# Single-head attention, layer norms and a sparse feed-forward layer choosing tokens

A Trainium2 kernel in raw Bass for eight cores, and a series of changes to it. Each change is traced through the code, then its result is given.

Each core folds the query and key weights into one product and the value and output weights into another, both held as bf16 in `arenaA`, and fills `vw` with the projected values. A loop over 64 half-rows of scores (32 token tiles, two key halves) computes a softmax per half, transposes it by DMA, and merges both halves with the residual and a layer norm. The controller logits then pick one token in each group of 16 for every expert, and matmuls gather, transform and scatter those tokens before a second layer norm writes `y`. Five queues are built in Python as lists of waits and operations; `Line.mark` counts compute completions and `dma` counts 16 for each transfer on its channel. The lists `bank_free`, `fed` and the `*_tok` tables carry these counts, and a token that is `None` adds no wait.

## The inputs

The reference program's inputs, by name, type and shape, before any split over the cores:

~~~text
L0_attn_x: float32 [8, 4096, 1024]
L0_attn_W_qkv: float32 [1024, 3072]
L0_attn_b_qkv: float32 [3072]
L0_attn_W_out: float32 [1024, 1024]
L0_attn_b_out: float32 [1024]
L0_ffn_controller: float32 [1024, 16, 4]
L0_ffn_f1: float32 [1024, 16, 4, 64]
L0_ffn_f2: float32 [16, 4, 64, 1024]
L0_ffn_bias: float32 [16, 4, 64]
~~~

## The kernel

This version passes the check below.

~~~python
import numpy as np
import ml_dtypes
from contextlib import ExitStack
import concourse.bass as bass
import concourse.mybir as mybir
from concourse.bass_utils import run_bass_kernel_spmd
F32 = mybir.dt.float32
BF16 = mybir.dt.bfloat16
AF = mybir.ActivationFunctionType
ALU = mybir.AluOpType
AX = mybir.AxisListType
S = 4096
D = 1024
NC = 8
ES = 64
FW = 64
G = S // 16
NT = S // 128
NH = 2 * NT
SCALE = 1.0 / 32.0
class Line:
    def __init__(self, sem):
        self.sem = sem
        self.n = 0
        self.ops = []
        self.passed = {}
    def wait(self, *tokens):
        for t in tokens:
            if t is not None and t[1] > self.passed.get(t[0], 0):
                self.passed[t[0]] = t[1]
                self.ops.append(("wait", t[0], t[1]))
    def do(self, fn):
        self.ops.append(("do", fn, None))
    def mark(self, fn):
        self.n += 1
        self.ops.append(("mark", fn, self.sem))
        return (self.sem, self.n)
def build_nc():
    nc = bass.Bass("TRN2", target_bir_lowering=False)
    def din(name, shape, dt=F32):
        return nc.dram_tensor(name, shape, dt, kind="ExternalInput").ap()
    x_d = din("x", [S, D])
    xt_d = din("xt", [D, S])
    wqt_d = din("wqt", [D, D])
    wkt_d = din("wkt", [D, D])
    wvt_d = din("wvt", [D, D])
    wo_d = din("wo", [D, D])
    bcol_d = din("bcol", [128, 24])
    bout_d = din("bout_t", [128, D])
    ctrl_d = din("ctrl", [128, NC * 128])
    f1_d = din("f1", [32 * 128, 1024])
    f2_d = din("f2", [ES * FW, D])
    fbias_d = din("fbias_t", [128, 32])
    tie_d = din("tie", [128, 136])
    glmask_d = din("glmask", [128, 8])
    ident_d = din("ident", [128, 128], BF16)
    y_d = nc.dram_tensor("y", [S, D], F32, kind="ExternalOutput").ap()
    hsp_d = nc.dram_tensor("hsp", [S, D], BF16, kind="Internal").ap()
    f1b_d = nc.dram_tensor("f1b", [32 * 128, 1024], BF16, kind="Internal").ap()
    f2b_d = nc.dram_tensor("f2b", [ES * FW, D], BF16, kind="Internal").ap()
    stack = ExitStack()
    def sb(name, shape, dt):
        return stack.enter_context(nc.sbuf_tensor(name, shape, dt))
    A = sb("arenaA", [128, 32768], BF16)
    B = sb("xT", [128, 32768], BF16)
    V = sb("vw", [128, 32768], BF16)
    WC = sb("wcrow", [128, 1024], F32)
    PC = sb("permC", [128, S], BF16)
    CB = sb("ctrlb", [128, NC * 128], BF16)
    IDT = sb("identb", [128, 128], BF16)
    FBT = sb("fbias", [128, 32], F32)
    GLM = sb("glm", [128, 8], F32)
    BC = sb("bcols", [128, 24], F32)
    BCB = sb("bcolsb", [128, 24], BF16)
    UB = sb("ubias", [128, 8], F32)
    SM = sb("small", [128, 64], F32)
    BN = sb("bnbuf", [128, 160], F32)
    PS = stack.enter_context(nc.psum_tensor("ps", [128, 4096], F32))
    def bank(i):
        return PS[:, i * 512:(i + 1) * 512]
    WV, WO, W2, AM = 0, 8192, 16384, 24576
    QP, P, PT, XR, HB, HT, RT = 0, 4096, 6144, 10240, 16384, 18432, 20480
    XRF = A[:, XR:XR + 6144].bitcast(F32)
    LGF = A[:, RT:RT + 544].bitcast(F32)
    LG = LGF[:, 0:128]
    TIE = LGF[:, 128:256]
    PEN = LGF[:, 256:264]
    GMX = LGF[:, 264:272]
    SCR = A[:, RT + 544:RT + 1568]
    PTM = A[:, 22528:24576]
    WQ, WK, STG = 0, 8192, 16384
    STF = V[:, STG:STG + 16384].bitcast(F32)
    CO = PC[:, 0:2048].bitcast(F32)
    EPS = SM[:, 0:1]
    T, VE, C, GP, SP = Line("sT"), Line("sV"), Line("sC"), Line("sG"), Line("sS")
    chans = {}
    def dma(q, chan, dst, src, **kw):
        chans[chan] = chans.get(chan, 0) + 16
        q.ops.append(("dma", lambda e, d=dst, s=src, k=kw: e.dma_start(d, s, **k), chan))
        return (chan, chans[chan])
    def mm(out, lhsT, rhs, first, last, mark=False, **kw):
        fn = lambda e, o=out, l=lhsT, r=rhs, a=first, z=last, k=kw: e.matmul(o, l, r, start=a, stop=z, **k)
        if mark:
            return T.mark(fn)
        T.do(fn)
    def tpose(out, src, ident):
        return T.mark(lambda e, o=out, s=src, i=ident: e.transpose(o, s, i))
    def act(out, src, func, **kw):
        return C.mark(lambda e, o=out, s=src, f=func, k=kw: e.activation(o, s, f, **k))
    def ve(method, *a, **kw):
        return VE.mark(lambda e, m=method, a=a, k=kw: m(e, *a, **k))
    copy = lambda e, *a, **k: e.tensor_copy(*a, **k)
    tt = lambda e, *a, **k: e.tensor_tensor(*a, **k)
    ts = lambda e, *a, **k: e.tensor_scalar(*a, **k)
    stt = lambda e, *a, **k: e.scalar_tensor_tensor(*a, **k)
    rmax = lambda e, *a, **k: e.reduce_max(*a, **k)
    recip = lambda e, *a, **k: e.reciprocal(*a, **k)
    bns = lambda e, *a, **k: e.bn_stats(*a, **k)
    bna = lambda e, *a, **k: e.bn_aggr(*a, **k)
    mset = lambda e, *a, **k: e.memset(*a, **k)
    d_bc = dma(C, "bc", BC[:], bcol_d)
    d_id = dma(C, "id", IDT[:], ident_d)
    d_bo = dma(C, "bo", WC[:], bout_d)
    d_fb = dma(C, "fb", FBT[:], fbias_d)
    d_gl = dma(C, "gl", GLM[:], glmask_d)
    d_cb = dma(GP, "cb", CB[:], ctrl_d)
    t_eps = ve(mset, EPS, 1e-5)
    VE.wait(d_bc)
    t_bcb = ve(copy, BCB[:], BC[:])
    feeds = []
    for d in range(NC):
        feeds.append((wkt_d[d * 128:(d + 1) * 128, :], V[:, WK + d * 1024:WK + (d + 1) * 1024]))
        feeds.append((wqt_d[d * 128:(d + 1) * 128, :], V[:, WQ + d * 1024:WQ + (d + 1) * 1024]))
    for d in range(NC):
        feeds.append((wvt_d[d * 128:(d + 1) * 128, :], A[:, WV + d * 1024:WV + (d + 1) * 1024]))
        feeds.append((wo_d[d * 128:(d + 1) * 128, :], A[:, WO + d * 1024:WO + (d + 1) * 1024]))
    for b in range(4):
        for c in range(NC):
            feeds.append((xt_d[c * 128:(c + 1) * 128, b * 1024:(b + 1) * 1024],
                          B[:, c * S + b * 1024:c * S + (b + 1) * 1024]))
    fed = [None] * len(feeds)
    def feed(j):
        src, dst = feeds[j]
        slot = STF[:, (j % 8) * 1024:(j % 8 + 1) * 1024]
        if j >= 8:
            SP.wait(fed[j - 8])
        landed = dma(SP, "st%d" % (j % 8), slot, src)
        if j % 2 == 0:
            VE.wait(landed)
            fed[j] = ve(copy, dst, slot)
        else:
            C.wait(landed)
            fed[j] = act(dst, slot, AF.Identity)
    bank_free = [None] * 8
    def product(dst, left, right, first_feed, part):
        for d in range(NC):
            T.wait(fed[first_feed + 2 * d], fed[first_feed + 2 * d + 1])
            for r in range(4):
                for h in range(2):
                    bk = r * 2 + h
                    if d == 0:
                        T.wait(bank_free[bk])
                    row = part * 4 + r
                    done = mm(bank(bk), left(d)[:, row * 128:(row + 1) * 128],
                              right(d)[:, h * 512:(h + 1) * 512], d == 0, d == NC - 1, mark=True)
                    if d == NC - 1:
                        out = A[:, dst + row * 1024 + h * 512:dst + row * 1024 + (h + 1) * 512]
                        yield bk, done, out
    def evacuate(triples):
        toks = []
        for n, (bk, done, out) in enumerate(triples):
            if n % 2 == 0:
                VE.wait(done)
                bank_free[bk] = ve(copy, out, bank(bk))
            else:
                C.wait(done)
                bank_free[bk] = act(out, bank(bk), AF.Identity)
            toks.append(bank_free[bk])
        return toks
    wk = lambda d: V[:, WK + d * 1024:WK + (d + 1) * 1024]
    wq = lambda d: V[:, WQ + d * 1024:WQ + (d + 1) * 1024]
    wv = lambda d: A[:, WV + d * 1024:WV + (d + 1) * 1024]
    wo = lambda d: A[:, WO + d * 1024:WO + (d + 1) * 1024]
    for j in range(16):
        feed(j)
    am_done = evacuate(list(product(AM, wq, wk, 0, 0)))
    for j in range(16, 24):
        feed(j)
    am_done += evacuate(list(product(AM, wq, wk, 0, 1)))
    for j in range(24, 32):
        feed(j)
    T.wait(t_bcb, bank_free[0], bank_free[1], bank_free[2])
    for m in range(NC):
        for d in range(NC):
            t_u = mm(bank(0)[:, m:m + 1], wk(d)[:, m * 128:(m + 1) * 128], BCB[:, d:d + 1],
                     d == 0, d == NC - 1, mark=(d == NC - 1))
    for h in range(2):
        for d in range(NC):
            t_wc = mm(bank(1 + h), BCB[:, 8 + d:9 + d].broadcast_to([128, 128]),
                      wq(d)[:, h * 512:(h + 1) * 512], d == 0, d == NC - 1, mark=(d == NC - 1))
    T.wait(bank_free[3], bank_free[4], fed[17], fed[19], fed[21], fed[23], fed[25], fed[27], fed[29], fed[31])
    for h in range(2):
        for d in range(NC):
            t_co = mm(bank(3 + h), BCB[:, 16 + d:17 + d].broadcast_to([128, 128]),
                      wo(d)[:, h * 512:(h + 1) * 512], d == 0, d == NC - 1, mark=(d == NC - 1))
    VE.wait(t_u)
    t_ub = ve(copy, UB[:], bank(0)[:, 0:8])
    VE.wait(t_co, d_bo)
    t_co2 = ve(tt, CO, PS[:, 3 * 512:5 * 512], WC[:], ALU.add)
    VE.wait(t_wc, t_co2)
    t_wcs = ve(copy, WC[:], PS[:, 512:3 * 512])
    bank_free[0], bank_free[1], bank_free[2] = t_ub, t_wcs, t_wcs
    bank_free[3], bank_free[4] = t_co2, t_co2
    w2_done = evacuate(list(product(W2, wv, wo, 16, 0)))
    for j in range(32, 40):
        feed(j)
    w2_done += evacuate(list(product(W2, wv, wo, 16, 1)))
    for j in range(40, 48):
        feed(j)
    T.wait(*w2_done)
    for t in range(NT):
        if t % 8 == 0:
            b = t // 8
            T.wait(*[fed[32 + b * 8 + c] for c in range(NC)])
            if b in (1, 2):
                for j in range(40 + b * 8, 48 + b * 8):
                    feed(j)
        if t == 16:
            VE.wait(*fed)
        for h in range(2):
            bk = (t * 2 + h) % 8
            T.wait(bank_free[bk])
            for c in range(NC):
                done = mm(bank(bk), B[:, c * S + t * 128:c * S + (t + 1) * 128],
                          A[:, W2 + c * 1024 + h * 512:W2 + c * 1024 + (h + 1) * 512],
                          c == 0, c == NC - 1, mark=(c == NC - 1))
            VE.wait(done)
            bank_free[bk] = ve(tt, V[:, t * 1024 + h * 512:t * 1024 + (h + 1) * 512],
                               bank(bk), CO[:, h * 512:(h + 1) * 512], ALU.add)
    v_done = t_co_used = bank_free[7]
    v_T = done
    cast_tok = [None, None]
    casts = [0]
    def cast_piece(n):
        if n < 32:
            cast_tok[0] = dma(GP, "fc1", f1b_d[n * 128:(n + 1) * 128, :], f1_d[n * 128:(n + 1) * 128, :])
        else:
            m = n - 32
            cast_tok[1] = dma(GP, "fc2", f2b_d[m * 128:(m + 1) * 128, :], f2_d[m * 128:(m + 1) * 128, :])
    XV = lambda i: XRF[:, (i % 3) * 1024:(i % 3 + 1) * 1024]
    HV = lambda i: A[:, HB + (i % 2) * 1024:HB + (i % 2 + 1) * 1024]
    HTV = lambda i: A[:, HT + (i % 2) * 1024:HT + (i % 2 + 1) * 1024]
    def sm(i, k, n=1):
        o = 4 + (i % 2) * 28 + k
        return SM[:, o:o + n]
    x_land = [None] * NT
    xr_free = [None] * NT
    c_tok = [None] * NT
    mx_tok = {}
    nb_tok = {}
    ex_tok = {}
    pt_tok = {}
    ct_tok = {}
    fac_tok = [None] * NT
    w_tok = [None] * NT
    m1_tok = [None] * NT
    m2_tok = [None] * NT
    agg_tok = [None] * NT
    rs_tok = [None] * NT
    h_tok = [None] * NT
    ht_tok = [None] * NT
    hst_tok = [None] * NT
    lgm_tok = [None] * NT
    lg_tok = [None] * NT
    prm_tok = [None] * NT
    ptr_tok = [None] * NT
    ptm_tok = [None] * NT
    d_tie = [None]
    def load_x(i):
        if i < NT:
            SP.wait(xr_free[i - 3] if i >= 3 else v_T)
            x_land[i] = dma(SP, "xr%d" % (i % 3), XV(i), x_d[i * 128:(i + 1) * 128, :])
    q_done = [None]
    def q_block(b):
        for m in range(NC):
            bk = m % 4
            T.wait(bank_free[bk])
            for c in range(NC):
                done = mm(bank(bk), A[:, AM + c * 1024 + m * 128:AM + c * 1024 + (m + 1) * 128],
                          B[:, c * S + b * 512:c * S + (b + 1) * 512], c == 0, c == NC - 1, mark=(c == NC - 1))
            q_done[0] = done
            C.wait(done)
            bank_free[bk] = act(A[:, QP + m * 512:QP + (m + 1) * 512], bank(bk), AF.Identity, bias=UB[:, m:m + 1])
        return bank_free[3]
    def scores(n):
        i, h = n // 2, n % 2
        for kb in range(4):
            T.wait(bank_free[kb])
            for c in range(NC):
                done = mm(bank(kb), A[:, QP + c * 512 + (i % 4) * 128:QP + c * 512 + (i % 4 + 1) * 128],
                          B[:, c * S + h * 2048 + kb * 512:c * S + h * 2048 + (kb + 1) * 512],
                          c == 0, c == NC - 1, mark=(c == NC - 1))
            mx_tok[n, kb] = done
    def maximum(n, kb):
        VE.wait(mx_tok[n, kb])
        mx_tok[n, kb] = ve(rmax, sm(n // 2, kb), bank(kb), AX.X)
    def row_const(i):
        VE.wait(x_land[i], t_wcs, c_tok[i - 1] if i >= 1 else None)
        c_tok[i] = ve(stt, SCR, XV(i), 1.0, WC[:], ALU.mult, ALU.mult, accum_out=sm(i, 5))
    def half_bias(n):
        i, h = n // 2, n % 2
        VE.wait(mx_tok[n, 3], ex_tok.get((n - 1, 1)))
        t = ve(rmax, sm(i, 4), sm(i, 0, 4), AX.X)
        VE.wait(t)
        t = ve(tt, sm(i, 6 + h), sm(i, 4), sm(i, 5), ALU.add)
        VE.wait(t)
        nb_tok[n] = ve(ts, sm(i, 8), sm(i, 6 + h), sm(i, 5), -SCALE, ALU.subtract, ALU.mult)
    def exponent(n):
        i, h = n // 2, n % 2
        C.wait(nb_tok[n])
        for p in range(2):
            C.wait(pt_tok.get((n - 1, p)))
            ex_tok[n, p] = act(A[:, P + p * 1024:P + (p + 1) * 1024], PS[:, p * 1024:(p + 1) * 1024], AF.Exp,
                               bias=sm(i, 8), scale=SCALE, accum_out=sm(i, 10 + 2 * h + p))
            bank_free[2 * p] = bank_free[2 * p + 1] = ex_tok[n, p]
    def turn(n):
        for p in range(2):
            SP.wait(ex_tok[n, p], ct_tok.get(n - 2))
            dst = A[:, PT + (n % 2) * 2048 + p * 1024:PT + (n % 2) * 2048 + (p + 1) * 1024].rearrange(
                "p (c r) -> p c r", c=8)
            pt_tok[n, p] = dma(SP, "pt%d" % ((n % 2) * 2 + p), dst, A[:, P + p * 1024:P + (p + 1) * 1024],
                               transpose=True)
    def context(n):
        i, h = n // 2, n % 2
        for kt in range(16):
            if kt % 8 == 0:
                T.wait(pt_tok[n, kt // 8])
            for v in range(2):
                bk = 4 + 2 * h + v
                if kt == 0:
                    T.wait(bank_free[bk])
                done = mm(bank(bk), A[:, PT + (n % 2) * 2048 + kt * 128:PT + (n % 2) * 2048 + (kt + 1) * 128],
                          V[:, (h * 16 + kt) * 1024 + v * 512:(h * 16 + kt) * 1024 + (v + 1) * 512],
                          kt == 0, kt == 15, mark=(kt == 15))
        ct_tok[n] = done
    def weights_of(i):
        VE.wait(nb_tok[2 * i], nb_tok[2 * i + 1])
        t = ve(tt, sm(i, 14), sm(i, 6), sm(i, 7), ALU.max)
        VE.wait(t)
        t = ve(ts, sm(i, 15), sm(i, 14), -SCALE, None, ALU.mult)
        C.wait(t)
        t = act(sm(i, 16, 2), sm(i, 6, 2), AF.Exp, bias=sm(i, 15), scale=SCALE)
        VE.wait(t, ex_tok[2 * i + 1, 1])
        t = ve(tt, sm(i, 18, 2), sm(i, 10, 4).rearrange("p (h t) -> p h t", t=2)[:, :, 0],
               sm(i, 10, 4).rearrange("p (h t) -> p h t", t=2)[:, :, 1], ALU.add)
        VE.wait(t)
        t = ve(tt, sm(i, 18, 2), sm(i, 18, 2), sm(i, 16, 2), ALU.mult)
        VE.wait(t)
        t = ve(tt, sm(i, 20), sm(i, 18), sm(i, 19), ALU.add)
        VE.wait(t)
        t = ve(recip, sm(i, 21), sm(i, 20))
        VE.wait(t)
        w_tok[i] = ve(ts, sm(i, 22, 2), sm(i, 16, 2), sm(i, 21), None, ALU.mult)
    def merge1(i):
        VE.wait(ct_tok[2 * i], w_tok[i], x_land[i])
        m1_tok[i] = ve(stt, XV(i), PS[:, 4 * 512:6 * 512], sm(i, 22), XV(i), ALU.mult, ALU.add)
        bank_free[4] = bank_free[5] = m1_tok[i]
    def merge2(i):
        VE.wait(ct_tok[2 * i + 1], m1_tok[i])
        m2_tok[i] = ve(stt, XV(i), PS[:, 6 * 512:8 * 512], sm(i, 23), XV(i), ALU.mult, ALU.add)
        bank_free[6] = bank_free[7] = m2_tok[i]
    def stats(i):
        VE.wait(m2_tok[i])
        o = (i % 2) * 16
        ve(bns, BN[:, o:o + 6], XV(i)[:, 0:512])
        t = ve(bns, BN[:, o + 6:o + 12], XV(i)[:, 512:1024])
        VE.wait(t)
        agg_tok[i] = ve(bna, BN[:, o + 12:o + 14], BN[:, o:o + 12])
    def rstd(i):
        o = (i % 2) * 16
        C.wait(agg_tok[i], t_eps)
        t = act(BN[:, o + 14:o + 15], BN[:, o + 13:o + 14], AF.Ln, bias=EPS)
        C.wait(t)
        rs_tok[i] = act(BN[:, o + 14:o + 15], BN[:, o + 14:o + 15], AF.Exp, scale=-0.5)
    def normal(i):
        o = (i % 2) * 16
        VE.wait(rs_tok[i], hst_tok[i - 2] if i >= 2 else None, ht_tok[i - 2] if i >= 2 else None)
        h_tok[i] = ve(ts, HV(i), XV(i), BN[:, o + 12:o + 13], BN[:, o + 14:o + 15], ALU.subtract, ALU.mult)
        xr_free[i] = h_tok[i]
    def store_h(i):
        GP.wait(h_tok[i])
        hst_tok[i] = dma(GP, "h%d" % (i % 2), hsp_d[i * 128:(i + 1) * 128, :], HV(i))
        SP.wait(h_tok[i], lgm_tok[i - 2] if i >= 2 else None)
        ht_tok[i] = dma(SP, "ht%d" % (i % 2), HTV(i).rearrange("p (c r) -> p c r", c=8), HV(i), transpose=True)
    def chosen_bank(i):
        return (3, 3) if i == NT - 1 else (6, 4)
    def logits(i):
        bk = chosen_bank(i)[0]
        T.wait(ht_tok[i], bank_free[bk], d_cb)
        for c in range(NC):
            done = mm(bank(bk)[:, 0:128], CB[:, c * 128:(c + 1) * 128], HTV(i)[:, c * 128:(c + 1) * 128],
                      c == 0, c == NC - 1, mark=(c == NC - 1))
        lgm_tok[i] = done
    def choose(i):
        bk = chosen_bank(i)[0]
        VE.wait(lgm_tok[i], d_tie[0])
        t = ve(tt, LG, bank(bk)[:, 0:128], TIE, ALU.add)
        bank_free[bk] = t
        VE.wait(t)
        l3 = LG.rearrange("p (g t) -> p g t", t=16)
        t = ve(rmax, GMX, l3, AX.X)
        VE.wait(t)
        t = ve(tt, GMX, GMX, PEN, ALU.add)
        VE.wait(t, t_co_used)
        prm_tok[i] = ve(tt, PC[:, i * 128:(i + 1) * 128].rearrange("p (g t) -> p g t", t=16), l3,
                        GMX.unsqueeze(2).broadcast_to([128, 8, 16]), ALU.is_equal)
    def turn_perm(i):
        bk = chosen_bank(i)[1]
        T.wait(prm_tok[i], bank_free[bk], d_id)
        ptr_tok[i] = tpose(bank(bk)[:, 0:64].bitcast(BF16), PC[:, i * 128:(i + 1) * 128], IDT[:])
    def keep_perm(i):
        VE.wait(ptr_tok[i])
        bk = chosen_bank(i)[1]
        v = bank(bk)[:, 0:64].bitcast(BF16).rearrange("p (q g e) -> p q e g", q=2, g=2)
        ptm_tok[i] = ve(rmax, PTM[:, i * 64:(i + 1) * 64].rearrange("p (q e) -> p q e", q=2), v, AX.X)
        bank_free[bk] = ptm_tok[i]
    SEL, INN, PB, F1S = 0, 8192, (24576, 16384), 28672
    INP, YS = (0, 16384), 24576
    YF = A[:, YS:YS + 8192].bitcast(F32)
    ST, MV, RS, SH = 32, 128, 144, 152
    hl_tok = {}
    pb_tok = {}
    g_tok = {}
    sel_tok = {}
    f1_ld = [None] * 32
    f1_tok = {}
    f2_ld = []
    in_tok = {}
    s_tok = {}
    inp_tok = {}
    sw_tok = [None] * 16
    co_tok = [None] * 64
    hr_ld = [None] * 64
    st_tok = [None] * 64
    ag_tok = [None] * NT
    ln2_tok = [None] * 8
    sh_tok = [None] * 8
    po_tok = [None] * 64
    y_dma = [None] * 64
    am_free = [None]
    def load_h(k, lo, hi, half):
        SP.wait(mx_tok[NH - 1, 3], pt_tok[NH - 1, 0], pt_tok[NH - 1, 1], *[hst_tok[t] for t in range(lo, hi)])
        cols = slice(half * 512, half * 512 + 512)
        tok = dma(SP, "hl%d" % (k + 10 * half),
                  B[:, lo * 1024:hi * 1024].rearrange("p (t d) -> p t d", d=1024)[:, :, cols],
                  hsp_d[lo * 128:hi * 128, :].rearrange("(t p) d -> p t d", p=128)[:, :, cols])
        for t in range(lo, hi):
            hl_tok[t, half] = tok
    h_parts = [(g, 4 * g, 4 * g + 4) for g in range(7)] + [(7, 28, 30), (8, 30, 31), (9, 31, 32)]
    def choices(ec, b):
        GP.wait(*[ptm_tok[t] for t in range(b * 8, b * 8 + 8)])
        GP.wait(d_gl, am_free[0])
        if ec == 1:
            GP.wait(hst_tok[NT - 1], hst_tok[NT - 2], ht_tok[NT - 1], ht_tok[NT - 2], lgm_tok[NT - 1])
        if ec >= 2:
            GP.wait(g_tok[(ec - 2) * 8 + 7, 2 * b + 1])
        o = PB[ec % 2] + b * 1024
        dst = A[:, o:o + 1024].rearrange("p (t g e i) -> p t g e i", t=8, g=2, e=16)
        src = PTM[:, b * 512:(b + 1) * 512].rearrange("p (t e) -> p t e", t=8)[:, :, ec * 16:(ec + 1) * 16]
        for g in range(2):
            pb_tok[ec, b] = GP.mark(lambda e, d=dst[:, :, g], s=src, g=g: e.tensor_tensor(
                d, s.unsqueeze(3).broadcast_to([128, 8, 16, 4]),
                GLM[:, g * 4:(g + 1) * 4].unsqueeze(1).unsqueeze(1).broadcast_to([128, 8, 16, 4]), ALU.mult))
    def gather(u, b, q):
        ec, c = u // 8, u % 8
        bk = b % 4 if u >= 3 or b >= 6 else b % 3
        T.wait(bank_free[bk], pb_tok[ec, b // 2])
        for k in range(4):
            t = b * 4 + k
            T.wait(hl_tok[t, c // 4])
            o = PB[ec % 2] + t * 128
            done = mm(bank(bk)[:, k * 128:(k + 1) * 128],
                      B[:, t * 1024 + c * 128:t * 1024 + (c + 1) * 128], A[:, o:o + 128],
                      k == 0, k == 3, mark=(k == 3))
        g_tok[u, b] = done
        src = bank(bk).rearrange("p (t x i) -> p x t i", t=4, i=4)
        o = SEL + (u % 2) * 4096
        dst = A[:, o:o + 4096].rearrange("p (x b t i) -> p x b t i", x=32, b=8, i=4)[:, :, b]
        q.wait(done, f1_tok.get((u - 2, b >= 6)))
        if q is C:
            tok = act(dst, src, AF.Identity)
        else:
            tok = ve(copy, dst, src)
        bank_free[bk] = tok
        sel_tok[u, b] = tok
    def load_f1(u):
        SP.wait(am_free[0], cast_tok[0], f1_tok.get((u - 4, True)))
        o = F1S + (u % 4) * 1024
        f1_ld[u] = dma(SP, "f1%d" % (u % 4), A[:, o:o + 1024], f1b_d[u * 128:(u + 1) * 128, :])
    def product1(u, parts=(0, 1)):
        ec, c = u // 8, u % 8
        lo, hi = (0 if 0 in parts else 96), (128 if 1 in parts else 96)
        T.wait(f1_ld[u], *[sel_tok[u, b] for b in range(lo // 16, hi // 16)])
        o = F1S + (u % 4) * 1024
        sel = A[:, SEL + (u % 2) * 4096:SEL + (u % 2 + 1) * 4096].rearrange("p (g e n) -> p g e n", g=2, e=16)
        for pl in range(8):
            if c == 0 and pl % 2 == 0:
                T.wait(bank_free[4 + pl // 2])
            out = PS[:, 2048 + pl * 256:2048 + (pl + 1) * 256].rearrange("p (g n) -> p g n", g=2)
            for r in range(2):
                pos = 4 * (pl // 2) + 2 * r + pl % 2
                done = mm(out[64 * r:64 * r + 64, :, lo:hi], A[:, o + (pl * 2 + r) * 64:o + (pl * 2 + r + 1) * 64],
                          sel[:, :, pos, lo:hi], c == 0 and pl % 2 == 0 and lo == 0, c == 7 and pl % 2 == 1,
                          mark=(pl == 7 and r == 1))
        for k in parts:
            f1_tok[u, k == 1] = done
    def rectify(ec):
        for pl in range(8):
            pr = ec * 8 + pl
            q = C if (pl // 2) % 2 == 0 else VE
            q.wait(f1_tok[ec * 8 + 7, True], d_fb)
            src = PS[:, 2048 + pl * 256:2048 + (pl + 1) * 256].rearrange("p (g b i) -> p g b i", g=2, b=4)
            dst = A[:, INN + pr * 256:INN + (pr + 1) * 256].rearrange("p (b g i) -> p g b i", g=2, b=4)
            if q is C:
                tok = act(dst, src, AF.Relu, bias=FBT[:, pr:pr + 1])
            else:
                tok = ve(ts, dst, src, FBT[:, pr:pr + 1], 0.0, ALU.add, ALU.max)
            in_tok[pr] = tok
            bank_free[4 + pl // 2] = tok
    def load_f2(k):
        SP.wait(ct_tok[NH - 1], cast_tok[1])
        f2_ld.append(dma(SP, "f2%d" % k, V[:, k * 4096:(k + 1) * 4096].rearrange("p (r d) -> p r d", d=1024),
                         f2b_d[k * 512:(k + 1) * 512, :].rearrange("(r p) d -> p r d", p=128)))
    def product2(j, k):
        if j > 15:
            return
        b, dq, b0 = j // 4, j % 4, (k % 2) * 2
        T.wait(bank_free[b0], bank_free[b0 + 1])
        for m in range(2):
            for h in range(2):
                for r in range(2):
                    pr = h * 16 + 2 * k + m
                    T.wait(f2_ld[pr // 4], in_tok[pr])
                    lo, hi = 64 * r, 64 * r + 64
                    done = mm(PS[64 * h:64 * h + 64, (b0 + r) * 512 + m * 256:(b0 + r) * 512 + (m + 1) * 256],
                              A[lo:hi, INN + pr * 256 + b * 64:INN + pr * 256 + (b + 1) * 64],
                              V[lo:hi, pr * 1024 + dq * 256:pr * 1024 + (dq + 1) * 256],
                              m == 0, m == 1, mark=(m == 1 and h == 1 and r == 1))
        s_tok[j, k] = done
    def product2_out(j, k, q):
        b0 = (k % 2) * 2
        src = PS[:, b0 * 512:b0 * 512 + 1024].rearrange("p (e d w) -> p d e w", e=4, w=2)
        o = INP[j % 2]
        dst = A[:, o:o + 8192].rearrange("p (d e w) -> p d e w", e=32, w=2)[:, :, 4 * k:4 * k + 4]
        q.wait(s_tok[j, k], sw_tok[j - 2] if j >= 2 else None, f1_tok[31, True], g_tok[31, 7])
        if q is C:
            tok = act(dst, src, AF.Identity)
        else:
            tok = ve(copy, dst, src)
        bank_free[b0] = bank_free[b0 + 1] = tok
        inp_tok[j, k] = tok
    def swap(j):
        VE.wait(*[inp_tok[j, k] for k in range(8)])
        VE.wait(g_tok[31, 7], co_tok[(j // 2 - 2) * 8 + 7] if j >= 4 else None)
        o, half = INP[j % 2], j // 2 % 2
        src = A[:, o:o + 8192].bitcast(F32).rearrange("p (d g w) -> p d g w", g=16, w=2)
        dst = B[:, half * 16384:(half + 1) * 16384].bitcast(F32).rearrange("p (g d w) -> p d g w", g=16, w=2)
        sw_tok[j] = ve(lambda e, *a: e.transpose(*a), dst[:, (j % 2) * 128:(j % 2 + 1) * 128], src)
    def place(m):
        s, i = m // 8, m % 8
        return s // 2, i, s % 2, s // 2 * 8 + i
    def hrv(m):
        return CB[:, (m % 2) * 512:(m % 2 + 1) * 512]
    def load_hr(m):
        b, i, half, t = place(m)
        SP.wait(lgm_tok[NT - 1], co_tok[m - 2] if m >= 2 else None)
        hr_ld[m] = dma(SP, "hr%d" % (m % 2), hrv(m), hsp_d[t * 128:(t + 1) * 128, half * 512:(half + 1) * 512])
    def combine(m):
        b, i, half, t = place(m)
        bk = 4 + m % 4
        T.wait(bank_free[bk], hr_ld[m], sw_tok[m // 8 * 2], sw_tok[m // 8 * 2 + 1])
        mm(bank(bk), IDT[:], hrv(m), True, False)
        vals = B[:, half * 16384:(half + 1) * 16384].rearrange("p (g d k w) -> p g d k w", g=16, k=2, w=2)
        for k in range(4):
            done = mm(bank(bk)[32 * k:32 * k + 32, :], PC[:, t * 128 + k * 32:t * 128 + (k + 1) * 32],
                      vals[:, 2 * i + k // 2, :, k % 2], False, True, mark=(k == 3), tile_position=(0, 32 * k))
        co_tok[m] = done
        if m + 2 < 64:
            load_hr(m + 2)
    def stats2(m):
        b, i, half, t = place(m)
        o = ST + i * 12 + half * 6
        VE.wait(co_tok[m], ag_tok[t - 8] if t >= 8 else None)
        st_tok[m] = ve(bns, BN[:, o:o + 6], bank(4 + m % 4))
        if half:
            VE.wait(st_tok[m], st_tok[m - 8], po_tok[m - 16] if m >= 16 else None, first_tok[m - 16] if m >= 16 else None)
            ag_tok[t] = ve(bna, BN[:, MV + i * 2:MV + i * 2 + 2], BN[:, ST + i * 12:ST + i * 12 + 12])
    def rstd2(g):
        b, q = g // 2, g % 2
        C.wait(*[ag_tok[b * 8 + q * 4 + i] for i in range(4)])
        C.wait(*[po_tok[max((b - 1) * 16 + 8 + q * 4 + i, 0)] for i in range(4)])
        if b:
            C.wait(*[first_tok[(b - 1) * 16 + 8 + q * 4 + i] for i in range(4)])
        rs = BN[:, RS + q * 4:RS + q * 4 + 4]
        var = BN[:, MV:MV + 16].rearrange("p (i w) -> p i w", w=2)[:, q * 4:q * 4 + 4, 1]
        k = act(rs, var, AF.Ln, bias=EPS)
        C.wait(k)
        ln2_tok[g] = act(rs, rs, AF.Exp, scale=-0.5)
    def shift2(g):
        b, q = g // 2, g % 2
        mean = BN[:, MV:MV + 16].rearrange("p (i w) -> p i w", w=2)[:, q * 4:q * 4 + 4, 0]
        VE.wait(ln2_tok[g])
        sh_tok[g] = ve(stt, BN[:, SH + q * 4:SH + q * 4 + 4], mean, -1.0, BN[:, RS + q * 4:RS + q * 4 + 4],
                       ALU.mult, ALU.mult)
    first_tok = [None] * 64
    def finish2(m):
        b, i, half, t = place(m)
        first = YF[:, i * 512:(i + 1) * 512]
        bk = 4 + m % 4
        if not half:
            C.wait(st_tok[m], y_dma[m - 16] if m >= 16 else f1_tok[31, True])
            po_tok[m] = act(first, bank(bk), AF.Identity)
        else:
            second = WC[:, (m % 2) * 512:(m % 2 + 1) * 512]
            o = MV + i * 2
            C.wait(sh_tok[t // 4], y_dma[last_second[m % 2]] if last_second[m % 2] else c_tok[NT - 1])
            last_second[m % 2] = m
            po_tok[m] = act(second, bank(bk), AF.Identity, scale=BN[:, RS + i:RS + i + 1], bias=BN[:, SH + i:SH + i + 1])
            SP.wait(po_tok[m])
            y_dma[m] = dma(SP, "yb%d" % (m % 2), y_d[t * 128:(t + 1) * 128, 512:1024], second)
            VE.wait(sh_tok[t // 4], po_tok[m - 8])
            first_tok[m] = ve(ts, first, first, BN[:, o:o + 1], BN[:, RS + i:RS + i + 1], ALU.subtract, ALU.mult)
            GP.wait(first_tok[m])
            y_dma[m - 8] = dma(GP, "ya%d" % i, y_d[t * 128:(t + 1) * 128, 0:512], first)
        bank_free[bk] = po_tok[m]
    last_second = [None, None]
    SP.wait(v_T)
    d_tie[0] = dma(SP, "tie", LGF[:, 128:264], tie_d)
    for i in range(3):
        load_x(i)
    T.wait(t_ub, v_done)
    q_block(0)
    row_const(0)
    T.wait(bank_free[3])
    scores(0)
    for kb in range(4):
        maximum(0, kb)
    half_bias(0)
    exponent(0)
    turn(0)
    for n in range(NH + 2):
        e = n + 1
        if e < NH:
            if e % 8 == 0:
                T.wait(q_block(e // 8))
                am_free[0] = q_done[0]
            scores(e)
        first = n >= 1 and n % 2 == 1 and (n - 1) // 2 < NT
        second = n >= 2 and n % 2 == 0 and (n - 2) // 2 < NT
        if first:
            merge1((n - 1) // 2)
        if second:
            merge2((n - 2) // 2)
        if e < NH:
            maximum(e, 0)
        if second:
            stats((n - 2) // 2)
            rstd((n - 2) // 2)
        if e < NH:
            maximum(e, 1)
        if n >= 3 and n % 2 == 1:
            choose((n - 3) // 2)
        if n >= 4 and n % 2 == 0:
            keep_perm((n - 4) // 2)
        if second:
            normal((n - 2) // 2)
            store_h((n - 2) // 2)
            load_x((n - 2) // 2 + 3)
        if e < NH:
            maximum(e, 2)
            maximum(e, 3)
            if e % 2 == 0:
                row_const(e // 2)
            half_bias(e)
            exponent(e)
            if e % 2 == 1:
                weights_of(e // 2)
            turn(e)
        if n < NH:
            GP.wait(ct_tok.get(n - 1))
            while casts[0] < min(64, (n + 1) * 64 // 52):
                cast_piece(casts[0])
                casts[0] += 1
            context(n)
        if n == 58:
            for u in range(4):
                load_f1(u)
            for b in range(3):
                choices(0, b)
        if e == NH - 1:
            for part in h_parts[:9]:
                load_h(*part, 0)
        if n == NH:
            load_h(*h_parts[9], 0)
            for part in h_parts:
                load_h(*part, 1)
            for b in range(6):
                gather(0, b, C)
            product1(0, (0,))
            for b in range(6):
                gather(1, b, C if b % 2 == 0 else VE)
        if n >= 2 and n % 2 == 0 and (n - 2) // 2 < NT:
            logits((n - 2) // 2)
        if n == NH:
            product1(1, (0,))
        if n == NH + 1:
            for b in range(6):
                gather(2, b, C)
        if n >= 3 and n % 2 == 1:
            turn_perm((n - 3) // 2)
    keep_perm(NT - 1)
    product1(2, (0,))
    choices(0, 3)
    for u in range(3):
        gather(u, 6, C)
        gather(u, 7, VE)
        if u > 0:
            product1(u - 1, (1,))
    for u in range(3, 33):
        if u < 32 and u % 8 == 3 and u // 8 < 3:
            for b in range(4):
                choices(u // 8 + 1, b)
        if u < 32:
            for b in range(4):
                gather(u, b, C if b % 2 == 0 else VE)
        product1(u - 1, (1,) if u == 3 else (0, 1))
        if u < 32:
            for b in range(4, 8):
                gather(u, b, C if b % 2 == 0 or (u % 2 == 0 and b == 7) else VE)
        if u + 3 < 32 or u == 3:
            for w in range(4 if u == 3 else u + 3, u + 4):
                load_f1(w)
        if u % 3 == 0 and u // 3 <= 8:
            load_f2(u // 3 - 1)
        if u % 8 == 0:
            rectify(u // 8 - 1)
    load_hr(0)
    load_hr(1)
    product2(0, 0)
    for j in range(20):
        make, new, old = j < 16, 0 <= j - 3 < 16, 0 <= j - 4 < 16
        turned = 1 <= j <= 16
        norm = old and (j - 4) % 4 >= 2
        g = (j - 4) // 4 * 2 + (j - 4) % 2
        if norm:
            rstd2(g)
        for k in range(8):
            if make:
                product2(*((j, k + 1) if k < 7 else (j + 1, 0)))
                by_vector = j < 3 and k % 2 == 0
                product2_out(j, k, VE if by_vector else C)
            if k == 0 and norm:
                shift2(g)
            if k == 2 and turned:
                swap(j - 1)
            if new and 2 <= k <= 5:
                combine((j - 3) * 4 + k - 2)
            if old and 1 <= k <= 4:
                finish2((j - 4) * 4 + k - 1)
        if new:
            for i in range(4):
                stats2((j - 3) * 4 + i)
    for c, v in chans.items():
        GP.wait((c, v))
    for q in (T, VE, C):
        GP.wait((q.sem, q.n))
    names = [q.sem for q in (T, VE, C, GP, SP)] + list(chans)
    sems = {s: stack.enter_context(nc.semaphore(s)) for s in names}
    def run(q, e):
        for kind, a, b in q.ops:
            if kind == "wait":
                e.wait_ge(sems[a], b)
            elif kind == "do":
                a(e)
            elif kind == "mark":
                a(e).then_inc(sems[b], 1)
            else:
                a(e).then_inc(sems[b], 16)
    block = stack.enter_context(nc.Block())
    with stack:
        block.tensor(lambda e: run(T, e))
        block.vector(lambda e: run(VE, e))
        block.scalar(lambda e: run(C, e))
        block.gpsimd(lambda e: run(GP, e))
        block.sync(lambda e: run(SP, e))
    return nc
def _lay_out(W_qkv, b_qkv, W_out, b_out, controller, f1, f2, fbias):
    f32 = lambda a: np.asarray(a, np.float32)
    cc = np.ascontiguousarray
    w = f32(W_qkv)
    b = f32(b_qkv)
    half, place = np.meshgrid(np.arange(2), np.arange(32), indexing="ij")
    es_at = ((half * 16 + 2 * (place // 4) + place % 2) * 2 + (place // 2) % 2)
    rows = np.repeat(es_at[:, None, :], 2, axis=1).reshape(128)
    ctrl = f32(controller).reshape(NC, 128, ES)[:, :, rows].transpose(1, 0, 2).reshape(128, NC * 128)
    tie = np.tile(np.linspace(0.0, 1e-6, 16, dtype=np.float32), (128, 8))
    parity = np.arange(128)[:, None] // 32 % 2
    pen = np.where(np.arange(8)[None, :] % 2 == parity, 0.0, 1e30).astype(np.float32)
    tie = np.concatenate([tie, pen], axis=1)
    group = np.array([(j % 4) * 2 + j // 4 for j in range(8)])
    return {
        "wqt": cc(w[:, 0:D].T), "wkt": cc(w[:, D:2 * D].T), "wvt": cc(w[:, 2 * D:3 * D].T),
        "wo": cc(f32(W_out)),
        "bcol": cc(b.reshape(24, 128).T),
        "bout_t": cc(np.tile(f32(b_out), (128, 1))),
        "ctrl": cc(ctrl),
        "f1": cc(f32(f1).reshape(NC, 128, 4, 1024).transpose(2, 0, 1, 3).reshape(32 * 128, 1024)),
        "f2": cc(f32(f2).reshape(ES * FW, D)),
        "fbias_t": cc(f32(fbias).reshape(32, 128).T),
        "tie": cc(tie),
        "glmask": cc((np.arange(128)[:, None] // 16 == group[None, :]).astype(np.float32)),
        "ident": cc(np.eye(128, dtype=ml_dtypes.bfloat16)),
    }
def kernel(L0_attn_x, L0_attn_W_qkv, L0_attn_b_qkv, L0_attn_W_out, L0_attn_b_out,
           L0_ffn_controller, L0_ffn_f1, L0_ffn_f2, L0_ffn_bias):
    x = np.asarray(L0_attn_x, dtype=np.float32)
    shared = _lay_out(L0_attn_W_qkv, L0_attn_b_qkv, L0_attn_W_out, L0_attn_b_out,
                      L0_ffn_controller, L0_ffn_f1, L0_ffn_f2, L0_ffn_bias)
    nc = build_nc()
    in_maps = []
    for b in range(x.shape[0]):
        m = dict(shared)
        m["x"] = np.ascontiguousarray(x[b])
        m["xt"] = np.ascontiguousarray(x[b].T)
        in_maps.append(m)
    res = run_bass_kernel_spmd(nc, in_maps, core_ids=list(range(x.shape[0])))
    return np.stack([np.asarray(r["y"], np.float32) for r in res.results], axis=0)
~~~

## The check

Each version is built for the chip and then run in the instruction-level simulator with its race detector on. The run must end, and the outputs must be finite and agree with the reference within bounds. A version can fail by a data race (a PSUM bank conflict among them), a semaphore race, a deadlock, NaN or inf, wrong values, a read of memory that it has not written, or a refusal by the build. The simulator fills memory that was never written with NaN and refuses most reads of bytes that still belong to an earlier tile.

## Change 1, to the kernel above

~~~diff
--- before.py
+++ after.py
@@ -142,6 +142,8 @@
     def feed(j):
         src, dst = feeds[j]
         slot = STF[:, (j % 8) * 1024:(j % 8 + 1) * 1024]
+        if len(dst.shape) == 3:
+            slot = slot.rearrange("p (t c) -> p t c", t=2)
         if j >= 8:
             SP.wait(fed[j - 8])
         landed = dma(SP, "st%d" % (j % 8), slot, src)
@@ -154,7 +156,7 @@
     bank_free = [None] * 8
     def product(dst, left, right, first_feed, part):
         for d in range(NC):
-            T.wait(fed[first_feed + 2 * d], fed[first_feed + 2 * d + 1])
+            T.wait(fed[first_feed + d // 2 * 3 + d % 2], fed[first_feed + (12 + d // 2 if part else d // 2 * 3 + 2)])
             for r in range(4):
                 for h in range(2):
                     bk = r * 2 + h
~~~

The change gives `feed` a two-part view of its staging slot when `dst` has three dimensions, and changes which entries of `fed` the tensor queue waits for in `product`. Two things are to be checked: whether the two tokens awaited for each `d` cover the casts that write `left(d)` and `right(d)`, and whether each entry of `feeds` meets a slot view of its own shape.

`feeds` alternates: entry `2 * d` casts `wk(d)` on the vector queue and entry `2 * d + 1` casts `wq(d)` on the scalar queue. `product(AM, wq, wk, 0, 0)` reads both for each `d`. At `d` = 0 the new line names `fed[0]` and `fed[2]`, which are vector counts 3 and 4. The writer of `left(0)`, `V[:, 0:1024]`, is `fed[1]`, scalar count 1, and no scalar count is awaited before the first matmul.

The gap widens with `d`. At `d` = 6 and 7 the matmuls need entries 12 to 15, but the indices reach only 9, 10 and 11: vector count 8 and scalar count 6, against the needed 10 and 8. These casts are the first writers of those columns of `vw`, so a matmul running ahead of its cast reads bytes that nothing has written.

All 64 entries of `feeds` have a two-dimensional `dst` of 128 by 1024, so `len(dst.shape) == 3` never holds and each meets the flat slot. The slot view is harmless; the tensor queue is left unordered against some of the casts into `V` that it reads.

Verdict: it reads memory that it has not written, or goes out of bounds.

Result: the version read memory that it had not written, or went out of bounds.

~~~text
RuntimeError: Attempt to read data for sbuf tensor vw (id: 8) accessed memory that's uninitialized
~~~

## Change 2, to the kernel above

~~~diff
--- before.py
+++ after.py
@@ -531,9 +531,7 @@
         SP.wait(ct_tok[NH - 1], cast_tok[1])
         f2_ld.append(dma(SP, "f2%d" % k, V[:, k * 4096:(k + 1) * 4096].rearrange("p (r d) -> p r d", d=1024),
                          f2b_d[k * 512:(k + 1) * 512, :].rearrange("(r p) d -> p r d", p=128)))
-    def product2(j, k):
-        if j > 15:
-            return
+    def unit(j, k, q):
         b, dq, b0 = j // 4, j % 4, (k % 2) * 2
         T.wait(bank_free[b0], bank_free[b0 + 1])
         for m in range(2):
@@ -546,13 +544,10 @@
                               A[lo:hi, INN + pr * 256 + b * 64:INN + pr * 256 + (b + 1) * 64],
                               V[lo:hi, pr * 1024 + dq * 256:pr * 1024 + (dq + 1) * 256],
                               m == 0, m == 1, mark=(m == 1 and h == 1 and r == 1))
-        s_tok[j, k] = done
-    def product2_out(j, k, q):
-        b0 = (k % 2) * 2
         src = PS[:, b0 * 512:b0 * 512 + 1024].rearrange("p (e d w) -> p d e w", e=4, w=2)
         o = INP[j % 2]
         dst = A[:, o:o + 8192].rearrange("p (d e w) -> p d e w", e=32, w=2)[:, :, 4 * k:4 * k + 4]
-        q.wait(s_tok[j, k], sw_tok[j - 2] if j >= 2 else None, f1_tok[31, True], g_tok[31, 7])
+        q.wait(done, sw_tok[j - 2] if j >= 2 else None, f1_tok[31, True], g_tok[31, 7])
         if q is C:
             tok = act(dst, src, AF.Identity)
         else:
@@ -593,14 +588,14 @@
         VE.wait(co_tok[m], ag_tok[t - 8] if t >= 8 else None)
         st_tok[m] = ve(bns, BN[:, o:o + 6], bank(4 + m % 4))
         if half:
-            VE.wait(st_tok[m], st_tok[m - 8], po_tok[m - 16] if m >= 16 else None, first_tok[m - 16] if m >= 16 else None)
+            VE.wait(st_tok[m], st_tok[m - 8], po_tok[m - 16] if m >= 16 else None, pool_tok[m - 16] if m >= 16 else None)
             ag_tok[t] = ve(bna, BN[:, MV + i * 2:MV + i * 2 + 2], BN[:, ST + i * 12:ST + i * 12 + 12])
     def rstd2(g):
         b, q = g // 2, g % 2
         C.wait(*[ag_tok[b * 8 + q * 4 + i] for i in range(4)])
         C.wait(*[po_tok[max((b - 1) * 16 + 8 + q * 4 + i, 0)] for i in range(4)])
         if b:
-            C.wait(*[first_tok[(b - 1) * 16 + 8 + q * 4 + i] for i in range(4)])
+            C.wait(*[pool_tok[(b - 1) * 16 + 8 + q * 4 + i] for i in range(4)])
         rs = BN[:, RS + q * 4:RS + q * 4 + 4]
         var = BN[:, MV:MV + 16].rearrange("p (i w) -> p i w", w=2)[:, q * 4:q * 4 + 4, 1]
         k = act(rs, var, AF.Ln, bias=EPS)
@@ -612,7 +607,7 @@
         VE.wait(ln2_tok[g])
         sh_tok[g] = ve(stt, BN[:, SH + q * 4:SH + q * 4 + 4], mean, -1.0, BN[:, RS + q * 4:RS + q * 4 + 4],
                        ALU.mult, ALU.mult)
-    first_tok = [None] * 64
+    pool_tok = [None] * 64
     def finish2(m):
         b, i, half, t = place(m)
         first = YF[:, i * 512:(i + 1) * 512]
@@ -626,12 +621,13 @@
             C.wait(sh_tok[t // 4], y_dma[last_second[m % 2]] if last_second[m % 2] else c_tok[NT - 1])
             last_second[m % 2] = m
             po_tok[m] = act(second, bank(bk), AF.Identity, scale=BN[:, RS + i:RS + i + 1], bias=BN[:, SH + i:SH + i + 1])
+            GP.wait(sh_tok[t // 4], po_tok[m - 8])
+            pool_tok[m] = GP.mark(lambda e, f=first, o=o, i=i: e.tensor_scalar(
+                f, f, BN[:, o:o + 1], BN[:, RS + i:RS + i + 1], ALU.subtract, ALU.mult))
             SP.wait(po_tok[m])
             y_dma[m] = dma(SP, "yb%d" % (m % 2), y_d[t * 128:(t + 1) * 128, 512:1024], second)
-            VE.wait(sh_tok[t // 4], po_tok[m - 8])
-            first_tok[m] = ve(ts, first, first, BN[:, o:o + 1], BN[:, RS + i:RS + i + 1], ALU.subtract, ALU.mult)
-            GP.wait(first_tok[m])
-            y_dma[m - 8] = dma(GP, "ya%d" % i, y_d[t * 128:(t + 1) * 128, 0:512], first)
+            SP.wait(pool_tok[m])
+            y_dma[m - 8] = dma(SP, "ya%d" % i, y_d[t * 128:(t + 1) * 128, 0:512], first)
         bank_free[bk] = po_tok[m]
     last_second = [None, None]
     SP.wait(v_T)
@@ -746,7 +742,6 @@
             rectify(u // 8 - 1)
     load_hr(0)
     load_hr(1)
-    product2(0, 0)
     for j in range(20):
         make, new, old = j < 16, 0 <= j - 3 < 16, 0 <= j - 4 < 16
         turned = 1 <= j <= 16
@@ -755,18 +750,18 @@
         if norm:
             rstd2(g)
         for k in range(8):
+            if k == 2 and norm:
+                shift2(g)
             if make:
-                product2(*((j, k + 1) if k < 7 else (j + 1, 0)))
-                by_vector = j < 3 and k % 2 == 0
-                product2_out(j, k, VE if by_vector else C)
-            if k == 0 and norm:
-                shift2(g)
+                by_vector = k % 2 == 0 if j < 3 else k == 0 or (k == 2 and not norm)
+                unit(j, k, VE if by_vector else C)
             if k == 2 and turned:
                 swap(j - 1)
-            if new and 2 <= k <= 5:
-                combine((j - 3) * 4 + k - 2)
-            if old and 1 <= k <= 4:
-                finish2((j - 4) * 4 + k - 1)
+            if 3 <= k <= 6:
+                if old:
+                    finish2((j - 4) * 4 + k - 3)
+                if new:
+                    combine((j - 3) * 4 + k - 3)
         if new:
             for i in range(4):
                 stats2((j - 3) * 4 + i)
~~~

The change merges `product2` and `product2_out` into `unit`, moves the first-half normalisation to GpSimd and its store to the `SP` queue, and reorders the last loop. Two things are to be checked: whether `YF` and the `MV` and `RS` columns of `BN` stay intact until the GpSimd `tensor_scalar` has read them, and whether every wait can be met in the new queue order.

`finish2` has the scalar queue write slice `i` of `YF` at half 0. At half 1 GpSimd waits for `sh_tok[t // 4]` and `po_tok[m - 8]`, then rewrites it in place; `SP` stores it after `pool_tok[m]`. The next scalar write of that slice waits for that store through `y_dma[m - 16]`. The mean in `MV` is replaced by `stats2` only after `pool_tok[m - 16]`, set three passes earlier. `rstd2` replaces `RS` after the four `pool_tok` of the previous `b`, set four passes earlier. None of these tokens is `None`. All operands are in SBUF, as the Trainium skill's page "PSUM — Partial Sum Buffer" demands of GpSimd.

A wait can only name a count that an earlier `mark` or `dma` has returned, and every queue keeps the order of the Python calls, so that order itself satisfies all waits. `shift2(g)` at `k == 2` precedes the first `finish2` at `k` = 3, so `sh_tok` exists. `finish2` of `m - 4` stands directly before `combine` of `m`, so `bank_free[bk]` is that `po_tok`. `unit` reads the pair it has just filled.

Verdict: it passes the check.

Result: the version passed the check.

## Change 3, on top of change 2

~~~diff
--- before.py
+++ after.py
@@ -626,10 +626,15 @@
                 f, f, BN[:, o:o + 1], BN[:, RS + i:RS + i + 1], ALU.subtract, ALU.mult))
             SP.wait(po_tok[m])
             y_dma[m] = dma(SP, "yb%d" % (m % 2), y_d[t * 128:(t + 1) * 128, 512:1024], second)
-            SP.wait(pool_tok[m])
-            y_dma[m - 8] = dma(SP, "ya%d" % i, y_d[t * 128:(t + 1) * 128, 0:512], first)
+            firsts.append(m)
         bank_free[bk] = po_tok[m]
     last_second = [None, None]
+    firsts = []
+    def store_first():
+        m = firsts.pop(0)
+        b, i, half, t = place(m)
+        SP.wait(pool_tok[m])
+        y_dma[m - 8] = dma(SP, "ya%d" % i, y_d[t * 128:(t + 1) * 128, 0:512], YF[:, i * 512:(i + 1) * 512])
     SP.wait(v_T)
     d_tie[0] = dma(SP, "tie", LGF[:, 128:264], tie_d)
     for i in range(3):
@@ -762,6 +767,10 @@
                     finish2((j - 4) * 4 + k - 3)
                 if new:
                     combine((j - 3) * 4 + k - 3)
+                if len(firsts) > 2:
+                    store_first()
+        while firsts:
+            store_first()
         if new:
             for i in range(4):
                 stats2((j - 3) * 4 + i)
~~~

The change queues the first-half output stores in a list, `firsts`, from which `store_first` issues them on `SP` later in the same pass over `j`. Two things are to be checked: whether `y_dma[m - 8]` is set before `finish2` takes it as the guard for rewriting that part of `YF`, and whether each delayed store waits for the `pool_tok` of the slice it sends.

`finish2(m)` at half 0 with `m >= 16` rewrites its slice of `YF` after `y_dma[m - 16]`, and `C.wait` would skip a `None`. That entry belongs to half-1 index `m - 8`, which enters `firsts` two passes before `finish2(m)`. In pass 6 indices 8 to 11 enter; the test `len(firsts) > 2` stores 8 at `k` = 5 and 9 at `k` = 6, and `while firsts:` stores 10 and 11 at the end of the pass. So `y_dma[0]` to `y_dma[3]` are set when pass 8 runs `finish2(16)` to `finish2(19)`. Passes 7 and 9 repeat this for `y_dma[4]` to `y_dma[7]`, and the list is empty after every pass, the last included.

`store_first` pops the oldest `m`, takes `i` from `place(m)`, and puts `SP.wait(pool_tok[m])` before the transfer of slice `i`. `pool_tok[m]` is assigned in `finish2(m)` before `firsts.append(m)`. The next writer of that slice is the scalar `act` for index `m + 8`, which waits for `y_dma[m - 8]`, exactly this store. Every added wait names a count already taken, so `SP` cannot stall in a circle.

Verdict: it passes the check.

Result: the version passed the check.
